# A change to a kernel

A Trainium2 kernel in raw Bass for eight cores. Each change is traced through the code before it is run; then its result is given, and at the end why.

## The reference

~~~python
import numpy as np
import jax
import jax.numpy as jnp
def _softmax(x, axis=-1):
    return jax.nn.softmax(x, axis=axis)
def _gelu(x):
    return jax.nn.gelu(x, approximate=True)
def _silu(x):
    return jax.nn.silu(x)
def _sigmoid(x):
    return jax.nn.sigmoid(x)
def _layernorm(x, axis=-1, eps=1e-05):
    m = jnp.mean(x, axis=axis, keepdims=True)
    v = jnp.var(x, axis=axis, keepdims=True)
    return (x - m) / jnp.sqrt(v + eps)
def _scatter_add(tgt, idx, src, axis=0):
    return tgt.at[idx].add(src)
def _segment_sum(src, seg, n):
    return jax.ops.segment_sum(src, seg, n)
kernel_name = 'mk_adj_preln_d2_adj_r2_20bb8a'
def setup_inputs(seed: int=0):
    np.random.seed(seed)
    _w = jnp.asarray
    def _rec_inputs():
        import jax
        import jax.numpy as jnp
        _gk = jax.random.key(seed)
        x = -0.0002928 + 1 * jax.random.normal(jax.random.fold_in(_gk, 1), (8, 1024, 128), jnp.float32)
        _a = jax.random.bernoulli(jax.random.fold_in(_gk, 2), 0.00195312, (1024, 1024))
        _a = jnp.logical_or(_a, jnp.swapaxes(_a, -1, -2))
        _a = jnp.logical_or(_a, jnp.eye(1024, dtype=bool))
        _af = _a.astype(jnp.float32)
        _af = _af * jax.random.uniform(jax.random.fold_in(_gk, 3), (1024, 1024), jnp.float32, 0.05, 1)
        adj = _af
        return (x, adj)
    x, adj = _rec_inputs()
    def _L0_gnn_setup():
        import jax, jax.numpy as jnp
        import numpy as np
        B, N, F_IN, F_OUT, K = (16, 1024, 128, 128, 3)
        def _scaled_laplacian(adj):
            n = adj.shape[0]
            A = adj * (1.0 - jnp.eye(n, dtype=adj.dtype))
            deg = A.sum(axis=1)
            safe = jnp.where(deg > 0, deg, 1.0)
            dinv = jnp.where(deg > 0, 1.0 / jnp.sqrt(safe), 0.0)
            return -(dinv[:, None] * A * dinv[None, :])
        key = jax.random.key(seed)
        k1, k2, k3, _ = jax.random.split(key, 4)
        x = jax.random.normal(k1, (B, N, F_IN), dtype=jnp.float32)
        adj = jax.random.uniform(k2, (N, N), dtype=jnp.float32)
        Ws = jax.random.normal(k3, (K, F_IN, F_OUT), dtype=jnp.float32) / np.float32(np.sqrt(F_IN))
        bias = jnp.zeros((F_OUT,), dtype=jnp.float32)
        return {'x': x, 'adj': adj, 'Ws': Ws, 'bias': bias}
    _L0_gnn_all = _L0_gnn_setup()
    _L0_gnn_in = {k: v for k, v in _L0_gnn_all.items() if k in ('Ws', 'bias')}
    del _L0_gnn_all
    def _L1_gnn_setup():
        import jax, jax.numpy as jnp
        import numpy as np
        from jax import lax
        CONV_ORDER = 3
        def _chebyshev(adj, x, order):
            def step(carry, _):
                nxt = jnp.einsum('ij,bjc->bic', adj, carry)
                return (nxt, nxt)
            _, xs = lax.scan(step, x, None, length=order)
            return jnp.moveaxis(xs, 0, -1)
        key = jax.random.key(seed)
        k1, k2, k3, k4 = jax.random.split(key, 4)
        B, E, C_in, C_out, K, n_adjs = (8, 2048, 128, 128, CONV_ORDER, 2)
        x_1 = jax.random.normal(k1, (B, E, C_in), dtype=jnp.float32)
        adj0 = jax.random.normal(k2, (E, E), dtype=jnp.float32) / np.sqrt(E)
        adj1 = jax.random.normal(k3, (E, E), dtype=jnp.float32) / np.sqrt(E)
        kdim = K * n_adjs + 1
        std = 1.414 * np.sqrt(2.0 / float((C_in + C_out) * kdim))
        weight_1 = std * jax.random.normal(k4, (C_in, C_out, kdim), dtype=jnp.float32)
        return {'x_1': x_1, 'adj0': adj0, 'adj1': adj1, 'weight_1': weight_1}
    _L1_gnn_all = _L1_gnn_setup()
    _L1_gnn_in = {k: v for k, v in _L1_gnn_all.items() if k in ('weight_1',)}
    del _L1_gnn_all
    return {'x': x, 'adj': adj, 'L0_gnn_Ws': _L0_gnn_in['Ws'], 'L0_gnn_bias': _L0_gnn_in['bias'], 'L1_gnn_weight_1': _L1_gnn_in['weight_1']}
def reference(x, adj, L0_gnn_Ws, L0_gnn_bias, L1_gnn_weight_1):
    import jax
    import jax.numpy as jnp
    def _L0_gnn_ref(x, adj, Ws, bias):
        import jax, jax.numpy as jnp
        import numpy as np
        B, N, F_IN, F_OUT, K = (16, 1024, 128, 128, 3)
        def _scaled_laplacian(adj):
            n = adj.shape[0]
            A = adj * (1.0 - jnp.eye(n, dtype=adj.dtype))
            deg = A.sum(axis=1)
            safe = jnp.where(deg > 0, deg, 1.0)
            dinv = jnp.where(deg > 0, 1.0 / jnp.sqrt(safe), 0.0)
            return -(dinv[:, None] * A * dinv[None, :])
        L = _scaled_laplacian(adj)
        Tx0 = x
        out = jnp.einsum('bnf,fo->bno', Tx0, Ws[0])
        Tx1 = jnp.einsum('mn,bnf->bmf', L, Tx0)
        out = out + jnp.einsum('bnf,fo->bno', Tx1, Ws[1])
        for k in range(2, K):
            Tx2 = 2.0 * jnp.einsum('mn,bnf->bmf', L, Tx1) - Tx0
            out = out + jnp.einsum('bnf,fo->bno', Tx2, Ws[k])
            Tx0, Tx1 = (Tx1, Tx2)
        return out + bias
    def _L1_gnn_ref(x_1, adj0, adj1, weight_1):
        import jax, jax.numpy as jnp
        import numpy as np
        from jax import lax
        CONV_ORDER = 3
        def _chebyshev(adj, x, order):
            def step(carry, _):
                nxt = jnp.einsum('ij,bjc->bic', adj, carry)
                return (nxt, nxt)
            _, xs = lax.scan(step, x, None, length=order)
            return jnp.moveaxis(xs, 0, -1)
        parts = [x_1[..., None], _chebyshev(adj0, x_1, CONV_ORDER), _chebyshev(adj1, x_1, CONV_ORDER)]
        x_all = jnp.concatenate(parts, axis=3)
        y_1 = jnp.einsum('bnik,iok->bno', x_all, weight_1)
        return y_1
    h = jnp.maximum(_layernorm(x, axis=-1), 0.0)
    x = x + _L0_gnn_ref(h, adj, L0_gnn_Ws, L0_gnn_bias)
    h = jnp.maximum(_layernorm(x, axis=-1), 0.0)
    x = x + _L1_gnn_ref(h, adj, adj, L1_gnn_weight_1)
    return x
_drawn_inputs = setup_inputs
def setup_inputs(seed=0):
    import zlib
    import numpy as np
    out = dict(_drawn_inputs(seed))
    spreads = {'L0_gnn_bias': (0.0, 0.1)}
    factors = {}
    for name, (base, spread) in spreads.items():
        noise = np.random.default_rng([zlib.crc32(name.encode()), seed]).standard_normal(out[name].shape)
        drawn = base * np.exp(spread * noise) if base else spread * noise
        out[name] = jnp.asarray(drawn.astype(out[name].dtype))
    for name, factor in factors.items():
        out[name] = (out[name] * factor).astype(out[name].dtype)
    return out
~~~

## The kernel

This version passes the check below.

~~~python
from contextlib import ExitStack
import concourse.bass as bass
from concourse import mybir
F32 = mybir.dt.float32
F16 = mybir.dt.float16
BF16 = mybir.dt.bfloat16
I32 = mybir.dt.int32
ALU = mybir.AluOpType
ACT = mybir.ActivationFunctionType
AX = mybir.AxisListType
CORES = 8
P = 128
EXPONENT = 0x7F800000
ONE_ULP = 1 << 23
BIAS = 127
LEAST_DEGREE = 2.0 ** -45
PART_LOG = 14
PART = 2.0 ** PART_LOG
H_SCALE = 2.0 ** 11
ONES_SCALE = 2.0 ** 30
ROW_ROOT = 32.5
EPS = 1e-5
SCALE_FIELD = 189
BATCHES = ((0, 1), (2,), (3,), (4, 5), (6, 7), (8,))
def build(nc, x, adj_t, w0, bias, w1, out):
    _, M, F = x.shape
    N = M * P
    HALF = N // 2
    Q = M // 2
    EXACT = (5, 6, 7)
    with ExitStack() as ctx:
        def sb(name, shape, dt=F32):
            return ctx.enter_context(nc.sbuf_tensor(name, shape, dt))
        def sem(name):
            return ctx.enter_context(nc.semaphore(name))
        A32 = sb("A32", [P, M, M, P])
        ATh = sb("ATh", [P, M, M, P], F16)
        ATl = sb("ATl", [P, M, M, P], F16)
        AZh = sb("AZh", [P, M, P], F16)
        AZl = sb("AZl", [P, M, P], F16)
        AZ32 = sb("AZ32", [P, len(EXACT), P])
        x_in = sb("x_in", [P, M, F])
        xb = sb("xb", [P, M, F])
        xn = sb("xn", [P, M, F])
        x2 = sb("x2", [P, M, F])
        R0 = sb("R0", [P, M, F])
        G = sb("G", [P, M, F])
        HW = sb("HW", [P, M, 2, F])
        HV = sb("HV", [P, M, 4, F])
        XV = sb("XV", [P, M, F])
        R = sb("R", [P, M, F])
        result = sb("result", [P, M, F])
        Zh = [sb(f"Zh{i}", [P, M, F], F16) for i in range(2)]
        Zl = [sb(f"Zl{i}", [P, M, F], F16) for i in range(2)]
        hTh = sb("hTh", [P, N], F16)
        hTl = sb("hTl", [P, N], F16)
        wcat = [sb("w0_in", [P, 3, F]), sb("w1_in", [P, 7, F])]
        NB = [3, 4]
        Wh = [sb(f"Wh{i}", [P, NB[i] * F], F16) for i in range(2)]
        Wl = [sb(f"Wl{i}", [P, NB[i] * F], F16) for i in range(2)]
        bias_b = sb("bias_b", [P, F])
        ident = sb("ident", [P, P])
        ident_bf = sb("ident_bf", [P, P], BF16)
        ones_bf = sb("ones_bf", [P, P], BF16)
        ones_16 = sb("ones_16", [P, 1], F16)
        ones_up = sb("ones_up", [P, 1])
        ones_rows_bf = sb("ones_rows_bf", [4, P], BF16)
        idle_src = sb("idle_src", [P, 4 * P], BF16)
        seed = sb("seed", [P, 1])
        first_root = sb("first_root", [P, 1])
        bn6 = sb("bn6", [P, M, 6])
        moments = sb("moments", [P, M, 2])
        var, sd, r0, nt, nt2, rstd, shift = (sb(n, [P, M]) for n in "var sd r0 nt nt2 rstd shift".split())
        gmax = sb("gmax", [P, M + 1])
        gmax_bf = gmax[:, :].bitcast(BF16).rearrange("p (m h) -> p m h", h=2)
        gpow, scale, back = (sb(n, [P, M + 1]) for n in "gpow scale back".split())
        deg_back = sb("deg_back", [P, M])
        root_in, root, positive, rinv0, rinv, d0, d1, d2, dp, dinv, dr2 = (
            sb(n, [P, M]) for n in "root_in root positive rinv0 rinv d0 d1 d2 dp dinv dr2".split())
        zw0, zrow1, alpha0, alpha1, ev2, ev3, ev4 = (
            sb(n, [P, M]) for n in "zw0 zrow1 alpha0 alpha1 ev2 ev3 ev4".split())
        squares = sb("squares", [P, 4])
        squares_bf = squares[:, :].bitcast(BF16).rearrange("p (m h) -> p m h", h=2)
        fpow, frinv = sb("fpow", [P, 1]), sb("frinv", [P, 1])
        bcols, bcolp = sb("bcols", [P, 4]), sb("bcolp", [P, 4])
        bmax, bdiag, bound = sb("bmax", [4, 1]), sb("bdiag", [4, 4], BF16), sb("bound", [P, 4])
        wscale1, wback0, wback1, k0, c1k, dmax_inv = (
            sb(n, [P, 1]) for n in "wscale1 wback0 wback1 k0 c1k dmax_inv".split())
        c0, c0inv, c1, c1inv, c2, c2inv, c3, c3inv, c4, c4inv, grow, growp, growi, q2, q2p, q2i = (
            sb(n, [P, 1]) for n in
            "c0 c0inv c1 c1inv c2 c2inv c3 c3inv c4 c4inv grow growp growi q2 q2p q2i".split())
        def bank(name):
            return ctx.enter_context(nc.psum_tensor(name, [P, 512], F32))
        psY = [bank("psY0"), bank("psY1")]
        psT = [bank("psT0"), bank("psT1")]
        psW = [bank(f"psW{i}") for i in range(4)]
        Y_BANKS = (psY[0], psY[1], psT[1], psW[0], psW[1], psW[2], psW[3], psT[0])
        deg_ps = psY[0][:, 0:M]
        total_ps = psY[1][:, 0:M + 1]
        f_ps = psY[1][:, M + 1:M + 2]
        x_landed = [sem(f"x_landed{a}") for a in range(2)]
        adj_landed = [sem(f"adj_landed{k}") for k in range(M)]
        (w0_landed, w1_landed, bias_landed, out_landed, consts, ident_made, dve_step, w0_ready, w1_ready,
         gram, gram_max, total, scaled, at_hi, at_lo, zd_hi, zd_lo, zd_exact,
         ln_var, ln_sd, ln_shift, xn_act, xn_pool, xn_dve, xT_done, hT_hi, hT_lo,
         w_hi, w_lo, w1_scaled, g_done, hw_done, hw_copied, g_copied, degrees, root_in_ready, root_ready, f_col, f_sum, z_scale,
         b_squares, b_roots, b_cols, b_row_ps, b_row, b_bc_ps, b_bound_read,
         z_hi, z_lo, y_done, r_made, r0_done, xb_done, x2_done, hv_ps, hv_copied, xv_made,
         result_made) = (sem(n) for n in """w0_landed w1_landed bias_landed out_landed consts ident_made dve_step w0_ready
         w1_ready gram gram_max total scaled at_hi at_lo zd_hi zd_lo zd_exact
         ln_var ln_sd ln_shift xn_act xn_pool xn_dve xT_done hT_hi hT_lo
         w_hi w_lo w1_scaled g_done hw_done hw_copied g_copied degrees root_in_ready root_ready f_col f_sum z_scale
         b_squares b_roots b_cols b_row_ps b_row b_bc_ps b_bound_read
         z_hi z_lo y_done r_made r0_done xb_done x2_done hv_ps hv_copied xv_made result_made""".split())
        def half(a):
            return slice(a * HALF, (a + 1) * HALF)
        def node_tile(t):
            return slice(t * P, (t + 1) * P)
        def tiles(a):
            return range(a * Q, (a + 1) * Q)
        def in_bank(t):
            return slice((t % Q) * F, (t % Q + 1) * F)
        def g_tile(t):
            return psW[t // Q][:, in_bank(t)]
        def y_tile(p, t):
            if p == 2:
                return Y_BANKS[Q + t // 2][:, t % 2 * F:(t % 2 + 1) * F]
            return Y_BANKS[t][:, 0:F]
        def slot(r):
            return r + 1
        def batch_of(r):
            return [i for i, b in enumerate(BATCHES) if slot(r) in b][0]
        def y_count(p, t):
            return p * M + t + 1
        def z_ready(p, k):
            return p * M + k + 1
        def r_count(p, t):
            return {0: 0, 2: M, 3: 2 * M}[p] + t + 1
        def upper_half(ap):
            return ap.bitcast(BF16).rearrange("p (i h) -> p i h", h=2)[:, :, 1]
        block = ctx.enter_context(nc.Block())
        @block.sync
        def _(sp):
            sp.dma_start(x_in[:, 0:Q, :], x[:, 0:Q, :]).then_inc(x_landed[0], 16)
            sp.dma_start(wcat[0][:, :, :], w0).then_inc(w0_landed, 16)
            sp.dma_start(A32[:, 0, :, :].rearrange("p k i -> p (k i)"), adj_t[0]).then_inc(adj_landed[0], 16)
            sp.dma_start(x_in[:, Q:M, :], x[:, Q:M, :]).then_inc(x_landed[1], 16)
            for r in range(1, M):
                sp.dma_start(A32[:, r, :, :].rearrange("p k i -> p (k i)"), adj_t[r]).then_inc(adj_landed[r], 16)
            sp.dma_start(bias_b[:, :], bias.partition_broadcast(P)).then_inc(bias_landed, 16)
            sp.dma_start(wcat[1][:, :, :], w1).then_inc(w1_landed, 16)
            for t in range(M):
                sp.wait_ge(result_made, t + 1)
                sp.dma_start(out[t], result[:, t, :]).then_inc(out_landed, 16)
            sp.wait_ge(out_landed, 16 * M)
        @block.gpsimd
        def _(pool):
            nc.gpsimd.memset(ident[:, :], 0.0).then_inc(ident_made, 1)
            pool.wait_ge(ident_made, 1)
            nc.gpsimd.affine_select(out=ident[:, :], in_=ident[:, :], compare_op=ALU.not_equal, fill=1.0, base=0,
                                    pattern=[[-1, P]], channel_multiplier=1).then_inc(ident_made, 1)
            def zero_diagonal(out_ap, in_ap, done):
                nc.gpsimd.affine_select(out=out_ap, in_=in_ap, compare_op=ALU.not_equal, fill=0.0, base=0,
                                        pattern=[[-1, P]], channel_multiplier=1).then_inc(done, 1)
            def zero_hi(r):
                pool.wait_ge(at_hi, r + 1)
                zero_diagonal(AZh[:, r, :], ATh[:, r, r, :], zd_hi)
            def zero_lo(r):
                pool.wait_ge(at_lo, r + 1)
                zero_diagonal(AZl[:, r, :], ATl[:, r, r, :], zd_lo)
            def zero_exact(r):
                pool.wait_ge(adj_landed[r], 16)
                zero_diagonal(AZ32[:, EXACT.index(r), :], A32[:, r, r, :], zd_exact)
            pool.wait_ge(w0_landed, 16)
            nc.gpsimd.tensor_tensor(wcat[0][:, 1, :], wcat[0][:, 1, :], wcat[0][:, 0, :], ALU.subtract).then_inc(w0_ready, 1)
            pool.wait_ge(w0_ready, 1)
            nc.gpsimd.tensor_scalar(wcat[0][:, 0, :], wcat[0][:, 0, :], 2.0, 1.0, ALU.mult, ALU.mult).then_inc(w0_ready, 1)
            pool.wait_ge(ln_shift, 1)
            for t in (2, 3, 6, 7):
                nc.gpsimd.tensor_scalar(xn[:, t, :], x_in[:, t, :], rstd[:, t:t + 1], shift[:, t:t + 1],
                                        ALU.mult, ALU.add).then_inc(xn_pool, 1)
            zero_hi(0)
            zero_lo(0)
            zero_hi(1)
            zero_lo(1)
            zero_hi(2)
            zero_exact(5)
            zero_lo(2)
            zero_hi(3)
            zero_exact(6)
            zero_lo(3)
            zero_hi(4)
            zero_exact(7)
            zero_lo(4)
            pool.wait_ge(w1_landed, 16)
            nc.gpsimd.tensor_tensor(wcat[1][:, 0:3, :], wcat[1][:, 0:3, :], wcat[1][:, 4:7, :], ALU.add).then_inc(w1_ready, 1)
            for r in EXACT:
                zero_hi(r)
                zero_lo(r)
            pool.wait_ge(bias_landed, 16)
            for a in range(2):
                pool.wait_ge(x_landed[a], 16)
                nc.gpsimd.tensor_tensor(xb[:, a * Q:(a + 1) * Q, :], x_in[:, a * Q:(a + 1) * Q, :],
                                        bias_b[:, :].unsqueeze(1).broadcast_to([P, Q, F]), ALU.add).then_inc(xb_done, 1)
            for a in range(2):
                pool.wait_ge(hw_copied, 2 * (a + 1))
                pool.wait_ge(xb_done, a + 1)
                nc.gpsimd.tensor_tensor(R0[:, a * Q:(a + 1) * Q, :], xb[:, a * Q:(a + 1) * Q, :],
                                        HW[:, a * Q:(a + 1) * Q, 0, :], ALU.add).then_inc(r0_done, 1)
            for a in range(2):
                pool.wait_ge(ln_shift, 2 + a)
                t = tiles(a)[3]
                nc.gpsimd.tensor_scalar(xn[:, t, :], x2[:, t, :], rstd[:, t:t + 1], shift[:, t:t + 1],
                                        ALU.mult, ALU.add).then_inc(xn_pool, 1)
            for t in range(M):
                pool.wait_ge(x2_done, t + 1)
                pool.wait_ge(hv_copied, t + 1)
                nc.gpsimd.tensor_tensor(XV[:, t, :], x2[:, t, :], HV[:, t, 3, :], ALU.add).then_inc(xv_made, 1)
        @block.scalar
        def _(act):
            def deviation(call, s):
                act.wait_ge(ln_var, call + 1)
                nc.scalar.activation(sd[:, s], var[:, s], ACT.Sqrt).then_inc(ln_sd, 1)
            def normalise(call, src, ts):
                act.wait_ge(ln_shift, call + 1)
                for t in ts:
                    nc.scalar.activation(xn[:, t, :], src[:, t, :], ACT.Identity, scale=rstd[:, t:t + 1],
                                         bias=shift[:, t:t + 1]).then_inc(xn_act, 1)
            def adjacency_hi(r):
                act.wait_ge(adj_landed[r], 16)
                act.wait_ge(scaled, batch_of(r) + 1)
                nc.scalar.activation(ATh[:, r, :, :], A32[:, r, :, :], ACT.Copy,
                                     scale=scale[:, slot(r):slot(r) + 1]).then_inc(at_hi, 1)
            def transposed_hi(call, ps):
                act.wait_ge(xT_done, call + 1)
                nc.scalar.activation(hTh[:, half(call % 2)], ps[:, :], ACT.Relu).then_inc(hT_hi, 1)
            def weights_hi(layer, s):
                nc.scalar.activation(Wh[layer][:, :], wcat[layer][:, 0:NB[layer], :].rearrange("p k o -> p (k o)"),
                                     ACT.Copy, scale=s).then_inc(w_hi, 1)
            def split_hi(p, k, src, s):
                nc.scalar.activation(Zh[p % 2][:, k, :], src, ACT.Copy, scale=s).then_inc(z_hi, 1)
            def hw_to_sbuf(i):
                act.wait_ge(hw_done, i + 1)
                ps = psW[2 + i % 2][:, :].rearrange("p (t w f) -> p t w f", t=2, w=2)
                nc.scalar.activation(HW[:, 2 * i:2 * i + 2, :, :], ps, ACT.Copy, scale=wback0[:, :]).then_inc(hw_copied, 1)
            def hv_to_sbuf(t):
                act.wait_ge(hv_ps, t + 1)
                nc.scalar.activation(HV[:, t, :, :].rearrange("p v f -> p (v f)"), psY[t % 2][:, :], ACT.Copy,
                                     scale=wback1[:, :]).then_inc(hv_copied, 1)
            act.wait_ge(consts, 6)
            nc.scalar.activation(first_root[:, :], seed[:, :], ACT.Sqrt)
            act.wait_ge(ident_made, 2)
            nc.scalar.activation(ident_bf[:, :], ident[:, :], ACT.Copy).then_inc(ident_made, 1)
            adjacency_hi(0)
            deviation(0, slice(0, M))
            act.wait_ge(w0_ready, 2)
            weights_hi(0, scale[:, 0:1])
            normalise(0, x_in, (0, 1, 4, 5))
            adjacency_hi(1)
            transposed_hi(0, psW[2])
            adjacency_hi(2)
            transposed_hi(1, psW[3])
            for r in range(3, M - 1):
                adjacency_hi(r)
            act.wait_ge(root_in_ready, 1)
            nc.scalar.activation(root[:, :], root_in[:, :], ACT.Sqrt).then_inc(root_ready, 1)
            for a in range(2):
                act.wait_ge(g_done, (a + 1) * Q)
                nc.scalar.activation(G[:, a * Q:(a + 1) * Q, :].rearrange("p t f -> p (t f)"), psW[a][:, :], ACT.Copy,
                                     scale=wback0[:, :]).then_inc(g_copied, 1)
            act.wait_ge(z_scale, 1)
            for k in range(M):
                act.wait_ge(g_copied, k // Q + 1)
                split_hi(0, k, G[:, k, :], zw0[:, k:k + 1])
            adjacency_hi(M - 1)
            for i in range(Q):
                hw_to_sbuf(i)
            act.wait_ge(b_squares, 1)
            nc.scalar.activation(bcols[:, :], squares[:, :], ACT.Sqrt).then_inc(b_roots, 1)
            act.wait_ge(z_scale, 2)
            for t in range(M):
                act.wait_ge(r_made, r_count(0, t))
                split_hi(1, t, R[:, t, :], zrow1[:, t:t + 1])
            act.wait_ge(w1_scaled, 1)
            act.wait_ge(w1_ready, 1)
            weights_hi(1, wscale1[:, :])
            deviation(1, slice(0, Q))
            normalise(1, x2, tiles(0)[:1])
            transposed_hi(2, psT[1])
            act.wait_ge(z_scale, 3)
            hv_to_sbuf(0)
            deviation(2, slice(Q, M))
            act.wait_ge(hv_copied, 1)
            split_hi(2, 0, HV[:, 0, 0, :], c2[:, :])
            hv_to_sbuf(1)
            normalise(2, x2, tiles(1)[:1])
            act.wait_ge(hv_copied, 2)
            split_hi(2, 1, HV[:, 1, 0, :], c2[:, :])
            for t in range(2, M):
                hv_to_sbuf(t)
                if t == 2:
                    transposed_hi(3, psW[0])
                act.wait_ge(hv_copied, t + 1)
                split_hi(2, t, HV[:, t, 0, :], c2[:, :])
            for p, s in ((3, c3), (4, c4)):
                for t in range(M):
                    act.wait_ge(r_made, r_count(p - 1, t))
                    split_hi(p, t, R[:, t, :], s[:, :])
        @block.tensor
        def _(pe):
            def norm_transposes(call, ps):
                for t in tiles(call % 2):
                    last = nc.tensor.transpose(ps[:, in_bank(t)], xn[:, t, :], ident[:, :])
                last.then_inc(xT_done, 1)
            def gram_of(blocks, ps):
                for i, b in enumerate(blocks):
                    last = nc.tensor.matmul(ps, upper_half(b), upper_half(b), start=(i == 0), stop=(i == len(blocks) - 1))
                return last
            def gram_bank(s):
                b = [i for i, batch in enumerate(BATCHES) if s in batch][0]
                i = BATCHES[b].index(s)
                return psT[b % 2][:, i * P:(i + 1) * P]
            def adjacency_gram(r):
                pe.wait_ge(adj_landed[r], 16)
                gram_of([A32[:, r, k, :] for k in range(M)], gram_bank(slot(r))).then_inc(gram, 1)
            def batch_total(b):
                pe.wait_ge(gram_max, b + 1)
                s = slice(BATCHES[b][0], BATCHES[b][-1] + 1)
                nc.tensor.matmul(total_ps[:, s], ones_bf[:, :], gmax_bf[:, s, 1], start=True, stop=True).then_inc(total, 1)
            def weight_products(out_ps, h_tile, w, layer):
                h, l = hTh[:, node_tile(h_tile)], hTl[:, node_tile(h_tile)]
                nc.tensor.matmul(out_ps, h, Wh[layer][:, w], start=True, stop=False)
                nc.tensor.matmul(out_ps, h, Wl[layer][:, w], start=False, stop=False)
                return nc.tensor.matmul(out_ps, l, Wh[layer][:, w], start=False, stop=True)
            def split_degrees(r):
                pe.wait_ge(at_hi, r + 1)
                pe.wait_ge(at_lo, r + 1)
                others = [k for k in range(M) if k != r]
                for part in (ATh, ATl):
                    for k in others:
                        nc.tensor.matmul(deg_ps[:, r:r + 1], part[:, r, k, :], ones_16[:, :],
                                         start=(part is ATh and k == others[0]), stop=False)
                pe.wait_ge(zd_hi, r + 1)
                nc.tensor.matmul(deg_ps[:, r:r + 1], AZh[:, r, :], ones_16[:, :], start=False, stop=False)
                pe.wait_ge(zd_lo, r + 1)
                nc.tensor.matmul(deg_ps[:, r:r + 1], AZl[:, r, :], ones_16[:, :], start=False, stop=True).then_inc(degrees, 1)
            def exact_degrees(r):
                pe.wait_ge(adj_landed[r], 16)
                others = [k for k in range(M) if k != r]
                for k in others:
                    nc.tensor.matmul(deg_ps[:, r:r + 1], A32[:, r, k, :], ones_up[:, :], start=(k == others[0]), stop=False)
                pe.wait_ge(zd_exact, EXACT.index(r) + 1)
                nc.tensor.matmul(deg_ps[:, r:r + 1], AZ32[:, EXACT.index(r), :], ones_up[:, :], start=False,
                                 stop=True).then_inc(degrees, 1)
            def keep_clock_up(ps, n):
                for _ in range(n):
                    nc.tensor.matmul(ps[:, :], ident_bf[:, :], idle_src[:, :], start=True, stop=True)
            def first_products(t):
                weight_products(g_tile(t), t, slice(0, F), 0).then_inc(g_done, 1)
            def second_products(i):
                for t in (2 * i, 2 * i + 1):
                    last = weight_products(psW[2 + i % 2][:, t % 2 * 2 * F:(t % 2 + 1) * 2 * F], t, slice(F, 3 * F), 0)
                last.then_inc(hw_done, 1)
            def adjacency(p, t, k):
                if p < 2 and k == t:
                    return AZh[:, t, :], AZl[:, t, :]
                return ATh[:, t, k, :], ATl[:, t, k, :]
            def bank_free(p, t):
                if p == 0:
                    if t in (3, 4):
                        pe.wait_ge(g_copied, 2)
                    elif t in (5, 6):
                        pe.wait_ge(hw_copied, Q)
                    elif t == 7:
                        pe.wait_ge(b_bound_read, 1)
                elif p == 1:
                    pe.wait_ge(r_made, r_count(0, t))
                elif p == 2:
                    if t % 2 == 0:
                        pe.wait_ge(x2_done, t // 2 + Q + 1)
                elif p == 3:
                    if t < Q:
                        pe.wait_ge(hv_copied, M)
                        pe.wait_ge(hT_lo, 4)
                    else:
                        pe.wait_ge(r_made, r_count(2, (t - Q) * 2 + 1))
                else:
                    pe.wait_ge(r_made, r_count(3, t))
            def product(p, t, ks):
                z, zl = Zh[p % 2], Zl[p % 2]
                if ks[0] == 0:
                    bank_free(p, t)
                if p == 0 and ks[0] == 0:
                    pe.wait_ge(at_hi, t + 1)
                    pe.wait_ge(at_lo, t + 1)
                    pe.wait_ge(zd_hi, t + 1)
                    pe.wait_ge(zd_lo, t + 1)
                for k in ks:
                    first = k == 0 and (p != 2 or t % 2 == 0)
                    h, l = adjacency(p, t, k)
                    pe.wait_ge(z_hi, z_ready(p, k))
                    nc.tensor.matmul(y_tile(p, t), h, z[:, k, :], start=first, stop=False)
                    nc.tensor.matmul(y_tile(p, t), l, z[:, k, :], start=False, stop=False)
                    pe.wait_ge(z_lo, z_ready(p, k))
                    last = nc.tensor.matmul(y_tile(p, t), h, zl[:, k, :], start=False,
                                            stop=(k == M - 1 and (p != 2 or t % 2 == 1)))
                    if k == M - 1:
                        last.then_inc(y_done, 1)
            def hv_products(t):
                if t >= 2:
                    pe.wait_ge(hv_copied, t - 1)
                pe.wait_ge(w_lo, 2)
                pe.wait_ge(hT_lo, 3 + t // Q)
                weight_products(psY[t % 2][:, :], t, slice(0, 4 * F), 1).then_inc(hv_ps, 1)
            def column_of_product(k):
                for t in range(M):
                    product(2, t, [k])
            pe.wait_ge(ident_made, 3)
            pe.wait_ge(consts, 6)
            pe.wait_ge(w0_ready, 2)
            gram_of([wcat[0][:, i, :] for i in range(NB[0])], gram_bank(0)).then_inc(gram, 1)
            adjacency_gram(0)
            batch_total(0)
            adjacency_gram(1)
            batch_total(1)
            pe.wait_ge(xn_act, 2)
            pe.wait_ge(xn_pool, 2)
            norm_transposes(0, psW[2])
            pe.wait_ge(xn_act, 4)
            pe.wait_ge(xn_pool, 4)
            norm_transposes(1, psW[3])
            adjacency_gram(2)
            batch_total(2)
            adjacency_gram(3)
            split_degrees(0)
            adjacency_gram(4)
            batch_total(3)
            adjacency_gram(5)
            split_degrees(1)
            exact_degrees(5)
            adjacency_gram(6)
            batch_total(4)
            split_degrees(2)
            exact_degrees(6)
            adjacency_gram(7)
            split_degrees(3)
            batch_total(5)
            exact_degrees(7)
            split_degrees(4)
            pe.wait_ge(w_lo, 1)
            pe.wait_ge(hT_lo, 1)
            for t in tiles(0):
                first_products(t)
            pe.wait_ge(hT_lo, 2)
            for t in tiles(1):
                first_products(t)
            pe.wait_ge(f_col, 1)
            nc.tensor.matmul(f_ps, ones_bf[:, :], squares_bf[:, 1:2, 1], start=True, stop=True).then_inc(f_sum, 1)
            second_products(0)
            second_products(1)
            keep_clock_up(psT[1], 2)
            for k in range(M):
                for t in (0, 1):
                    product(0, t, [k])
            pe.wait_ge(w1_ready, 1)
            gram_of([wcat[1][:, i, :] for i in range(NB[1])], psT[0][:, 0:P]).then_inc(gram, 1)
            product(0, 2, range(M))
            product(0, 3, range(M))
            pe.wait_ge(hw_copied, 1)
            second_products(2)
            pe.wait_ge(hw_copied, 2)
            second_products(3)
            product(0, 4, range(M))
            product(0, 5, range(M))
            pe.wait_ge(b_cols, 1)
            nc.tensor.matmul(psT[0][0:4, 0:P], upper_half(bcolp[:, :]), ident_bf[:, :], start=True,
                             stop=True).then_inc(b_row_ps, 1)
            product(0, 6, range(Q))
            pe.wait_ge(b_row, 1)
            nc.tensor.matmul(psT[0][:, 0:4], ones_rows_bf[:, :], bdiag[:, :], start=True, stop=True).then_inc(b_bc_ps, 1)
            product(0, 6, range(Q, M))
            product(0, 7, range(M))
            for t in (0, 1):
                product(1, t, range(M - 2))
            for t in (0, 1):
                product(1, t, range(M - 2, M))
            for t in range(2, M - 2):
                product(1, t, range(M))
            product(1, M - 2, range(Q))
            pe.wait_ge(xn_act, 5)
            pe.wait_ge(xn_dve, 1)
            pe.wait_ge(xn_pool, 5)
            norm_transposes(2, psT[1])
            product(1, M - 2, range(Q, M))
            product(1, M - 1, range(M))
            hv_products(0)
            hv_products(1)
            hv_products(2)
            column_of_product(0)
            hv_products(3)
            pe.wait_ge(xn_act, 6)
            pe.wait_ge(xn_dve, 2)
            pe.wait_ge(xn_pool, 6)
            norm_transposes(3, psW[0])
            column_of_product(1)
            column_of_product(2)
            hv_products(4)
            hv_products(5)
            column_of_product(3)
            hv_products(6)
            hv_products(7)
            for t in range(M):
                product(2, t, range(Q, M))
            for p in (3, 4):
                for t in (0, 1):
                    product(p, t, range(M - 2))
                for t in (0, 1):
                    product(p, t, range(M - 2, M))
                for t in range(2, M):
                    product(p, t, range(M))
        @block.vector
        def _(dve):
            steps = [0]
            def step(instruction):
                instruction.then_inc(dve_step, 1)
                steps[0] += 1
                return steps[0]
            def tile_statistics(t, src, made=0):
                if made:
                    dve.wait_ge(x2_done, made)
                return step(nc.vector.bn_stats(bn6[:, t, :], src[:, t, :]))
            def norm_variance(ts, statistics):
                for t, n in zip(ts, statistics):
                    dve.wait_ge(dve_step, n)
                    last = nc.vector.bn_aggr(moments[:, t, :], bn6[:, t, :])
                dve.wait_ge(dve_step, step(last))
                s = slice(ts[0], ts[-1] + 1)
                nc.vector.tensor_scalar(var[:, s], moments[:, s, 1], EPS, None, ALU.add).then_inc(ln_var, 1)
            def norm_factors(call, s):
                dve.wait_ge(ln_sd, call + 1)
                n = step(nc.vector.reciprocal(r0[:, s], sd[:, s]))
                dve.wait_ge(dve_step, n)
                n = step(nc.vector.tensor_tensor(nt[:, s], r0[:, s], var[:, s], ALU.mult))
                dve.wait_ge(dve_step, n)
                n = step(nc.vector.scalar_tensor_tensor(nt2[:, s], nt[:, s], -0.5 * H_SCALE, r0[:, s], ALU.mult, ALU.mult))
                dve.wait_ge(dve_step, n)
                n = step(nc.vector.scalar_tensor_tensor(rstd[:, s], nt2[:, s], 1.5 * H_SCALE, r0[:, s], ALU.add, ALU.mult))
                dve.wait_ge(dve_step, n)
                nc.vector.scalar_tensor_tensor(shift[:, s], moments[:, s, 0], -1.0, rstd[:, s], ALU.mult,
                                               ALU.mult).then_inc(ln_shift, 1)
            def normalise(src, ts):
                for t in ts:
                    last = nc.vector.tensor_scalar(xn[:, t, :], src[:, t, :], moments[:, t, 0:1], rstd[:, t:t + 1],
                                                   ALU.subtract, ALU.mult)
                last.then_inc(xn_dve, 1)
            def transposed_lo(call, ps):
                h = half(call % 2)
                dve.wait_ge(hT_hi, call + 1)
                nc.vector.scalar_tensor_tensor(hTl[:, h], ps[:, :], 0.0, hTh[:, h], ALU.max, ALU.subtract).then_inc(hT_lo, 1)
            def power_of_two(out_ap, in_ap):
                return step(nc.vector.tensor_scalar(out_ap.bitcast(I32), in_ap.bitcast(I32), EXPONENT, None, ALU.bitwise_and))
            def half_exponent(out_ap, in_ap):
                return step(nc.vector.tensor_scalar(out_ap.bitcast(I32), in_ap.bitcast(I32), 1, EXPONENT,
                                                    ALU.logical_shift_right, ALU.bitwise_and))
            def inverse_power(out_ap, pow_ap, log):
                return nc.vector.tensor_scalar(out_ap.bitcast(I32), pow_ap.bitcast(I32), -1.0,
                                               float((2 * BIAS + log) * ONE_ULP), ALU.mult, ALU.add)
            def inverse_root(out_ap, half_ap, log):
                return nc.vector.tensor_scalar(out_ap.bitcast(I32), half_ap.bitcast(I32), -1.0,
                                               float((SCALE_FIELD + log) * ONE_ULP), ALU.mult, ALU.add)
            def batch_maximum(b):
                dve.wait_ge(gram, BATCHES[b][-1] + 1)
                n = len(BATCHES[b])
                s = slice(BATCHES[b][0], BATCHES[b][-1] + 1)
                nc.vector.tensor_reduce(gmax[:, s], psT[b % 2][:, 0:n * P].rearrange("p (m i) -> p m i", m=n), AX.X,
                                        ALU.max).then_inc(gram_max, 1)
            def batch_scale(b):
                dve.wait_ge(total, b + 1)
                s = slice(BATCHES[b][0], BATCHES[b][-1] + 1)
                n = half_exponent(gpow[:, s], total_ps[:, s])
                dve.wait_ge(dve_step, n)
                inverse_root(scale[:, s], gpow[:, s], PART_LOG).then_inc(scaled, 1)
                return n
            def adjacency_lo(r):
                dve.wait_ge(at_hi, r + 1)
                nc.vector.scalar_tensor_tensor(ATl[:, r, :, :], A32[:, r, :, :], scale[:, slot(r):slot(r) + 1],
                                               ATh[:, r, :, :], ALU.mult, ALU.subtract).then_inc(at_lo, 1)
            def weights_lo(layer, s):
                dve.wait_ge(w_hi, layer + 1)
                nc.vector.scalar_tensor_tensor(Wl[layer][:, :], wcat[layer][:, 0:NB[layer], :].rearrange("p k o -> p (k o)"),
                                               s, Wh[layer][:, :], ALU.mult, ALU.subtract).then_inc(w_lo, 1)
            def split_lo(p, k, src, s):
                nc.vector.scalar_tensor_tensor(Zl[p % 2][:, k, :], src, s, Zh[p % 2][:, k, :], ALU.mult,
                                               ALU.subtract).then_inc(z_lo, 1)
            nc.vector.memset(seed[:, :], 1.0).then_inc(consts, 1)
            nc.vector.memset(ones_bf[:, :], 1.0).then_inc(consts, 1)
            nc.vector.memset(ones_16[:, :], 1.0).then_inc(consts, 1)
            nc.vector.memset(ones_up[:, :], ONES_SCALE).then_inc(consts, 1)
            nc.vector.memset(ones_rows_bf[:, :], 1.0).then_inc(consts, 1)
            nc.vector.memset(idle_src[:, :], 0.0).then_inc(consts, 1)
            step(nc.vector.memset(deg_back[:, EXACT[0]:M], 1.0 / ONES_SCALE))
            dve.wait_ge(x_landed[0], 16)
            statistics = [tile_statistics(t, x_in) for t in tiles(0)]
            batch_maximum(0)
            dve.wait_ge(x_landed[1], 16)
            statistics += [tile_statistics(t, x_in) for t in tiles(1)[:2]]
            batch_scale(0)
            statistics += [tile_statistics(t, x_in) for t in tiles(1)[2:]]
            norm_variance(range(M), statistics)
            batch_maximum(1)
            norm_factors(0, slice(0, M))
            batch_scale(1)
            adjacency_lo(0)
            batch_maximum(2)
            dve.wait_ge(scaled, 1)
            weights_lo(0, scale[:, 0:1])
            batch_scale(2)
            adjacency_lo(1)
            batch_maximum(3)
            transposed_lo(0, psW[2])
            batch_scale(3)
            adjacency_lo(2)
            transposed_lo(1, psW[3])
            batch_maximum(4)
            adjacency_lo(3)
            batch_scale(4)
            batch_maximum(5)
            adjacency_lo(4)
            n_last_power = batch_scale(5)
            dve.wait_ge(dve_step, n_last_power)
            to_back = float((2 * BIAS - SCALE_FIELD - PART_LOG) * ONE_ULP)
            n_back = step(nc.vector.tensor_scalar(back[:, :].bitcast(I32), gpow[:, :].bitcast(I32), to_back, None, ALU.add))
            nc.vector.tensor_scalar(k0[:, :], scale[:, 0:1], 1 / 16, 2.0 ** 40, ALU.mult, ALU.min)
            dve.wait_ge(dve_step, n_back)
            n = step(nc.vector.tensor_scalar(deg_back[:, 0:EXACT[0]], back[:, 1:1 + EXACT[0]], 1.0, None, ALU.mult))
            n_wback = step(nc.vector.tensor_scalar(wback0[:, :], back[:, 0:1], 1 / H_SCALE, None, ALU.mult))
            dve.wait_ge(degrees, M)
            dve.wait_ge(dve_step, n_wback)
            nc.vector.scalar_tensor_tensor(root_in[:, :], deg_ps, LEAST_DEGREE, deg_back[:, :], ALU.max,
                                           ALU.mult).then_inc(root_in_ready, 1)
            n_pos = step(nc.vector.tensor_scalar(positive[:, :], deg_ps, 0.0, None, ALU.is_gt))
            dve.wait_ge(root_in_ready, 1)
            n = step(nc.vector.reciprocal(rinv0[:, :], root_in[:, :]))
            dve.wait_ge(dve_step, n)
            n_rinv = step(nc.vector.tensor_tensor(rinv[:, :], rinv0[:, :], positive[:, :], ALU.mult))
            dve.wait_ge(dve_step, n_rinv)
            nc.vector.tensor_reduce(squares[:, 1:2], rinv[:, :], AX.X, ALU.max).then_inc(f_col, 1)
            dve.wait_ge(root_ready, 1)
            n = step(nc.vector.reciprocal(d0[:, :], root[:, :]))
            dve.wait_ge(dve_step, n)
            n = step(nc.vector.tensor_tensor(d1[:, :], d0[:, :], root_in[:, :], ALU.mult))
            n_dp = step(nc.vector.tensor_tensor(dp[:, :], d0[:, :], positive[:, :], ALU.mult))
            dve.wait_ge(dve_step, n)
            n = step(nc.vector.scalar_tensor_tensor(d2[:, :], d1[:, :], -0.5, d0[:, :], ALU.mult, ALU.mult))
            dve.wait_ge(f_sum, 1)
            n_f = half_exponent(fpow[:, :], f_ps)
            dve.wait_ge(dve_step, n)
            n_d = step(nc.vector.scalar_tensor_tensor(dinv[:, :], d2[:, :], 1.5, dp[:, :], ALU.add, ALU.mult))
            dve.wait_ge(dve_step, n_f)
            n = step(inverse_root(frinv[:, :], fpow[:, :], 0))
            dve.wait_ge(dve_step, n)
            nc.vector.tensor_scalar(zw0[:, :], dinv[:, :], frinv[:, :], k0[:, :], ALU.mult, ALU.mult).then_inc(z_scale, 1)
            n_c0 = step(nc.vector.tensor_scalar(c0[:, :], frinv[:, :], k0[:, :], None, ALU.mult))
            n_2 = step(nc.vector.tensor_tensor(dr2[:, :], rinv[:, :], gmax[:, 1:M + 1], ALU.mult))
            nc.vector.tensor_reduce(squares[:, 0:1], gmax[:, 1:M + 1], AX.X, ALU.max)
            dve.wait_ge(dve_step, n_c0)
            n_c0 = step(inverse_power(c0inv[:, :], c0[:, :], 0))
            dve.wait_ge(dve_step, n_2)
            n_sq = step(nc.vector.tensor_reduce(squares[:, 2:3], dr2[:, :], AX.X, ALU.max))
            dve.wait_ge(dve_step, n_c0)
            n_alpha = step(nc.vector.scalar_tensor_tensor(alpha0[:, :], dinv[:, :], c0inv[:, :], back[:, 1:M + 1],
                                                          ALU.mult, ALU.mult))
            for k in range(M):
                dve.wait_ge(z_hi, z_ready(0, k))
                split_lo(0, k, G[:, k, :], zw0[:, k:k + 1])
            for r in EXACT:
                adjacency_lo(r)
            dve.wait_ge(gram, M + 2)
            dve.wait_ge(dve_step, n_sq)
            nc.vector.tensor_reduce(squares[:, 3:4], psT[0][:, 0:P], AX.X, ALU.max).then_inc(b_squares, 1)
            dve.wait_ge(dve_step, n_alpha)
            def first_sum(t):
                dve.wait_ge(y_done, t + 1)
                dve.wait_ge(hw_copied, t // 2 + 1)
                nc.vector.scalar_tensor_tensor(R[:, t, :], y_tile(0, t), alpha0[:, t:t + 1], HW[:, t, 1, :],
                                               ALU.mult, ALU.subtract).then_inc(r_made, 1)
            def first_lo(t):
                dve.wait_ge(r_made, r_count(0, t))
                dve.wait_ge(z_hi, z_ready(1, t))
                split_lo(1, t, R[:, t, :], zrow1[:, t:t + 1])
            first_sum(0)
            dve.wait_ge(b_roots, 1)
            nc.vector.tensor_scalar(bcolp[:, :].bitcast(I32), bcols[:, :].bitcast(I32), EXPONENT, None,
                                    ALU.bitwise_and).then_inc(b_cols, 1)
            first_sum(1)
            dve.wait_ge(b_row_ps, 1)
            n = step(nc.vector.tensor_reduce(bmax[:, :], psT[0][0:4, 0:P], AX.X, ALU.max))
            dve.wait_ge(dve_step, n)
            nc.vector.tensor_scalar(bdiag[:, :], ident_bf[0:4, 0:4], bmax[:, :], None, ALU.mult).then_inc(b_row, 1)
            first_sum(2)
            dve.wait_ge(b_bc_ps, 1)
            nc.vector.tensor_scalar(bound[:, :], psT[0][:, 0:4], 2.0, 2.0 ** -60, ALU.mult, ALU.max).then_inc(b_bound_read, 1)
            dve.wait_ge(b_bound_read, 1)
            n = step(nc.vector.tensor_scalar(grow[:, :], bound[:, 1:2], bound[:, 2:3], None, ALU.mult))
            n_inv = step(inverse_power(dmax_inv[:, :], bound[:, 1:2], 0))
            dve.wait_ge(dve_step, n)
            n = step(nc.vector.tensor_scalar(grow[:, :], grow[:, :], ROW_ROOT, 1.0, ALU.mult, ALU.add))
            dve.wait_ge(dve_step, n)
            n = power_of_two(growp[:, :], grow[:, :])
            n_w = step(inverse_power(wscale1[:, :], bound[:, 3:4], PART_LOG + 1))
            dve.wait_ge(dve_step, n)
            n = step(inverse_power(growi[:, :], growp[:, :], -1))
            dve.wait_ge(dve_step, n_inv)
            n_2 = step(nc.vector.tensor_scalar(c1k[:, :], dmax_inv[:, :], k0[:, :], None, ALU.mult))
            dve.wait_ge(dve_step, n)
            dve.wait_ge(dve_step, n_2)
            n = step(nc.vector.tensor_scalar(c1[:, :], c1k[:, :], growi[:, :], None, ALU.mult))
            dve.wait_ge(dve_step, n)
            nc.vector.tensor_scalar(zrow1[:, :], dinv[:, :], c1[:, :], None, ALU.mult).then_inc(z_scale, 1)
            n_c1 = step(inverse_power(c1inv[:, :], c1[:, :], 0))
            for t in range(3, 6):
                first_sum(t)
            for t in range(3):
                first_lo(t)
            first_sum(6)
            for t in range(3, 6):
                first_lo(t)
            first_sum(7)
            for t in range(6, M):
                first_lo(t)
            nc.vector.tensor_scalar(wback1[:, :], bound[:, 3:4], 0.5 / (PART * H_SCALE), None, ALU.mult)
            dve.wait_ge(dve_step, n_w)
            nc.vector.tensor_scalar(q2[:, :], bound[:, 0:1], ROW_ROOT, 1.0, ALU.mult, ALU.add).then_inc(w1_scaled, 1)
            n = step(nc.vector.tensor_scalar(c2inv[:, :], bound[:, 3:4], 16 / PART, None, ALU.mult))
            dve.wait_ge(w1_scaled, 1)
            n_q = power_of_two(q2p[:, :], q2[:, :])
            dve.wait_ge(dve_step, n_c1)
            n_alpha = step(nc.vector.scalar_tensor_tensor(alpha1[:, :], dinv[:, :], c1inv[:, :], back[:, 1:M + 1],
                                                          ALU.mult, ALU.mult))
            dve.wait_ge(dve_step, n)
            n = step(inverse_power(c2[:, :], c2inv[:, :], 0))
            nc.vector.tensor_scalar(ev2[:, :], back[:, 1:M + 1], c2inv[:, :], None, ALU.mult)
            dve.wait_ge(dve_step, n_q)
            n_q = step(inverse_power(q2i[:, :], q2p[:, :], -1))
            n_3 = step(nc.vector.tensor_scalar(c3inv[:, :], c2inv[:, :], q2p[:, :], 2.0, ALU.mult, ALU.mult))
            dve.wait_ge(dve_step, n)
            dve.wait_ge(dve_step, n_q)
            n = step(nc.vector.tensor_scalar(c3[:, :], c2[:, :], q2i[:, :], None, ALU.mult))
            dve.wait_ge(dve_step, n_3)
            n_4 = step(nc.vector.tensor_scalar(c4inv[:, :], c3inv[:, :], q2p[:, :], 2.0, ALU.mult, ALU.mult))
            nc.vector.tensor_scalar(ev3[:, :], back[:, 1:M + 1], c3inv[:, :], None, ALU.mult)
            dve.wait_ge(dve_step, n)
            nc.vector.tensor_scalar(c4[:, :], c3[:, :], q2i[:, :], None, ALU.mult).then_inc(z_scale, 1)
            dve.wait_ge(dve_step, n_4)
            n_ev = step(nc.vector.tensor_scalar(ev4[:, :], back[:, 1:M + 1], c4inv[:, :], None, ALU.mult))
            weights_lo(1, wscale1[:, :])
            def second_state(t):
                dve.wait_ge(y_done, y_count(1, t))
                nc.vector.scalar_tensor_tensor(x2[:, t, :], y_tile(1, t), alpha1[:, t:t + 1], R0[:, t, :],
                                               ALU.mult, ALU.add).then_inc(x2_done, 1)
                return tile_statistics(t, x2, t + 1)
            def hv_lo(t):
                dve.wait_ge(hv_copied, t + 1)
                dve.wait_ge(z_hi, z_ready(2, t))
                split_lo(2, t, HV[:, t, 0, :], c2[:, :])
            dve.wait_ge(dve_step, n_alpha)
            dve.wait_ge(r0_done, 2)
            norm_variance(tiles(0), [second_state(t) for t in tiles(0)])
            norm_factors(1, slice(0, Q))
            normalise(x2, tiles(0)[1:3])
            statistics = [second_state(t) for t in tiles(1)[:2]]
            transposed_lo(2, psT[1])
            statistics += [second_state(t) for t in tiles(1)[2:]]
            norm_variance(tiles(1), statistics)
            norm_factors(2, slice(Q, M))
            normalise(x2, tiles(1)[1:3])
            dve.wait_ge(z_scale, 3)
            hv_lo(0)
            hv_lo(1)
            transposed_lo(3, psW[0])
            for t in range(2, M):
                hv_lo(t)
            dve.wait_ge(dve_step, n_ev)
            for p, v, ev, s in ((2, 1, ev2, c3), (3, 2, ev3, c4)):
                for t in range(M):
                    dve.wait_ge(y_done, y_count(p, t // 2 * 2 + 1 if p == 2 else t))
                    nc.vector.scalar_tensor_tensor(R[:, t, :], y_tile(p, t), ev[:, t:t + 1], HV[:, t, v, :], ALU.mult,
                                                   ALU.add).then_inc(r_made, 1)
                    if t > 0:
                        dve.wait_ge(z_hi, z_ready(p + 1, t - 1))
                        split_lo(p + 1, t - 1, R[:, t - 1, :], s[:, :])
                dve.wait_ge(z_hi, z_ready(p + 1, M - 1))
                split_lo(p + 1, M - 1, R[:, M - 1, :], s[:, :])
            for t in range(M):
                dve.wait_ge(y_done, y_count(4, t))
                dve.wait_ge(xv_made, t + 1)
                nc.vector.scalar_tensor_tensor(result[:, t, :], y_tile(4, t), ev4[:, t:t + 1], XV[:, t, :], ALU.mult,
                                               ALU.add).then_inc(result_made, 1)
_INS = ["x", "adj", "L0_gnn_Ws", "L0_gnn_bias", "L1_gnn_weight_1"]
def kernel(**inputs):
    import numpy as _np
    import concourse.bacc as _bacc
    from concourse import mybir as _mybir
    from concourse.bass_utils import run_bass_kernel_spmd as _run
    nc = _bacc.Bacc("TRN2", target_bir_lowering=False, num_devices=1)
    a = {n: _np.asarray(inputs[n]) for n in _INS}
    B, N, F = a["x"].shape
    M = N // P
    a["x"] = a["x"].reshape(B, M, P, F).transpose(0, 2, 1, 3)
    a["adj"] = a["adj"].reshape(M, P, M, P).transpose(0, 3, 2, 1)
    a["L0_gnn_Ws"] = a["L0_gnn_Ws"][[2, 0, 1]].transpose(1, 0, 2)
    a["L1_gnn_weight_1"] = a["L1_gnn_weight_1"].transpose(0, 2, 1)[:, [3, 2, 1, 0, 6, 5, 4]]
    a = {n: _np.ascontiguousarray(v) for n, v in a.items()}
    args = []
    for name in _INS:
        shape = a[name].shape[1:] if name == "x" else a[name].shape
        args.append(nc.dram_tensor(f"in_{name}_dram", shape, _mybir.dt.from_np(a[name].dtype), kind="ExternalInput").ap())
    args.append(nc.dram_tensor("out_0_dram", (M, P, F), _mybir.dt.float32, kind="ExternalOutput").ap())
    build(nc, *args)
    maps = [{f"in_{n}_dram": a[n][c] if n == "x" else a[n] for n in _INS} for c in range(CORES)]
    r = _run(nc, maps, core_ids=list(range(CORES)))
    return _np.stack([r.results[c]["out_0_dram"].reshape(N, F) for c in range(CORES)])
~~~

## The check

Each version is built for the chip and then run in the instruction-level simulator with its race detector on. The run must end, and the outputs must be finite and agree with the reference within bounds. A version can fail by a data race, a semaphore race, a deadlock, NaN or inf, wrong values, a read of memory that it has not written, or a refusal by the build. The simulator fills memory that was never written with NaN and refuses most reads of bytes that still belong to an earlier tile.

## Change 1, to the kernel above

~~~diff
--- before.py
+++ after.py
@@ -731,7 +731,7 @@
             nc.vector.tensor_scalar(wback1[:, :], bound[:, 3:4], 0.5 / (PART * H_SCALE), None, ALU.mult)
             dve.wait_ge(dve_step, n_w)
             nc.vector.tensor_scalar(q2[:, :], bound[:, 0:1], ROW_ROOT, 1.0, ALU.mult, ALU.add).then_inc(w1_scaled, 1)
-            n = step(nc.vector.tensor_scalar(c2inv[:, :], bound[:, 3:4], 16 / PART, None, ALU.mult))
+            n = step(nc.vector.tensor_scalar(c2inv[:, :], bound[:, 3:4], 0.25 / PART, None, ALU.mult))
             dve.wait_ge(w1_scaled, 1)
             n_q = power_of_two(q2p[:, :], q2[:, :])
             dve.wait_ge(dve_step, n_c1)
~~~

### Trace

1. The diff has one hunk. On the vector queue, `c2inv` is now `bound[:, 3:4]` times `0.25 / PART` rather than `16 / PART`. The buffer is still [P,1] fp32, and the `step` count, waits and semaphores are unchanged. The readers of `c2inv` are `c2`, `ev2`, `c3inv`, and through these `c3`, `c4inv`, `ev3`, `c4` and `ev4`.

2. Does ordering or legality move? The instruction is the same `tensor_scalar` with another fp32 immediate. `n` still gates `c2` through `dve.wait_ge(dve_step, n)`, and `z_scale` still reaches 3 after `c4`. No race or deadlock can come from a constant.

3. Does the algebra stay consistent? `inverse_power(c2, c2inv, 0)` computes 254·2^23 minus the field, which is the exact reciprocal of a power of two. `ev2` multiplies by `c2inv`, so the scale is undone exactly. 0.25/2^14 = 2^-16 is a power of two, and so is `bound`. `c3inv` is `c2inv·q2p·2` and `c3` is `c2·q2i`, with `q2i` = 1/(2·q2p), so they remain reciprocal. Only the range of the fp16 parts remains in question.

4. What is `bound[:, 3]`? The w1 gram sums four blocks in `wcat[1][:, 0:4]`. Three of them are sums of two weights (`wcat[1][:, 0:3]` plus `4:7`) and one is single. The weight std is 1.414·sqrt(2/(256·7)) = 0.0472, variance 0.00223. A diagonal entry is about 128·(3·0.00446 + 0.00223) = 2.0, with a spread of about 0.13 over columns, so the maximum is about 2.3. Its root is about 1.5. The `EXPONENT` mask gives 1, and `bound` multiplies by 2.0, giving 2.
   Check by `wscale1`: 2^15/2 = 2^14. `wback1` is 2·0.5/(2^14·2^11) = 2^-25, which undoes 2^14 and 2^11. This is consistent.

5. `c2` before: c2inv = 2·16/2^14 = 2^-9, c2 = 2^9. A normalised row has norm at most sqrt(128) = 11.3, below 16, so |HV| ≤ 16·bound and HV·c2 ≤ 2^14. That fits fp16, whose largest finite value is 65504.
   `c2` after: c2inv = 2·0.25/2^14 = 2^-15, c2 = 2^15. The guaranteed limit becomes 2^20, and overflow begins at |HV| ≈ 2.0.

6. Do the actual values of `HV[:, t, 0, :]` reach 2.0? Slot 0 is the combined weight (index 3 plus index 6), element variance 0.00446. `h` is the relu of a layernorm, second moment about 0.5. The variance of HV is about 128·0.5·0.00446 = 0.286, std 0.53. The threshold 2.0 is about 3.7 sigma. Each core holds 1024·128 = 131072 such values, so about two dozen exceed it per core, and the largest is near 2.5 or more. Columns with larger norms or sums lengthen the tail. 2.5·32768 = 81920, above 65504.

7. Where does it land? `split_hi(2, t, HV[:, t, 0, :], c2[:, :])` writes `Zh[0]`, declared `F16`, by `ACT.Copy` with that scale. Tile 0 has 16384 values, so about three exceed; over tiles 0 to 7 an excess is all but certain. An fp16 conversion of 81920 gives inf. `split_lo` then forms 81920 − inf = −inf in `Zl[0]`.
   Product 2 multiplies `ATh` by `Zh`, and many entries of the sparse adjacency are zero, so 0·inf is NaN. The NaN spreads through that feature column, then R, pass 3 and pass 4 to `result`.

8. Could the conversion clamp at 65504 instead? Then `split_lo` would hold 81920 − 65504 = 16416, which fits fp16, and the pair would nearly recover the value. The Trainium skill does not say how ScalarE rounds an fp16 overflow; an IEEE conversion gives inf. This is the one escape.

9. Later passes: `q2` is 32.5·bound0 + 1. With bound0 of 2 or 4, q2p is 64 or 128 and q2i is 2^-7 or 2^-8, so c3 is about 2^8 or 2^7. R of order ten stays near 2560, so pass 3 does not overflow by itself. Pass 4 is smaller still. The fault is confined to pass 2.

10. Weighing: ordering, space and legality are untouched, and the scaling cancels exactly. The fp16 split at c2 = 2^15 leaves its range on every core, on any schedule. The forecast is inf in `Zh[0]`, then NaN in the output.

Verdict before the run: it produces NaN or inf (chance of passing: 6 in 100).

### Result

The version produced NaN or inf.

~~~text
NonfiniteError: Zh0 has 2 nonfinite elements, 0.01220703125%
~~~

## Trying a fix

Steps 5 to 7 found this: `0.25 / PART` makes `c2` 2^15, so `HV[:, t, 0, :]` beyond about 2.0 overflows fp16 `Zh0`. The message's 2 elements at 0.01220703125% fit one tile of 16384. The factor must keep the row-norm limit inside fp16.

~~~diff
--- before.py
+++ after.py
@@ -732,5 +732,5 @@
             dve.wait_ge(dve_step, n_w)
             nc.vector.tensor_scalar(q2[:, :], bound[:, 0:1], ROW_ROOT, 1.0, ALU.mult, ALU.add).then_inc(w1_scaled, 1)
-            n = step(nc.vector.tensor_scalar(c2inv[:, :], bound[:, 3:4], 0.25 / PART, None, ALU.mult))
+            n = step(nc.vector.tensor_scalar(c2inv[:, :], bound[:, 3:4], 4 / PART, None, ALU.mult))
             dve.wait_ge(w1_scaled, 1)
             n_q = power_of_two(q2p[:, :], q2[:, :])
~~~

With `4 / PART`, c2 is 2^11, still four times the original scale. A row norm of 11.3 and a column norm of at most 2 limit the scaled HV to about 46300, below 65504. Passes 3 and 4 keep that limit, since `q2p` times 2 covers the growth of each. The factor is a power of two, so it cancels exactly, and no wait or count moves. The remaining risk is an unseen second fault, which is small. Chance of passing: 97 in 100.

The patched version passed the check.

The pass confirms that `4 / PART` keeps this input's values in fp16; it does not prove the row-norm limit for other inputs, and the patched version was not run on a chip. The patch cures the fault. It gives up a factor of 16 of the 64 by which the change raised `c2`. By the forecast's own arithmetic `2 / PART` would break the limit.

## Why change 1 failed

The rule comes from the code: what `split_hi` stores in `Zh[0]`, declared `F16`, must stay below about 65520 in magnitude, where rounding to fp16 becomes inf. Before the change, `16 / PART` protected the line: a normalised row's norm lies below 16, which kept the scaled value within 2^14.

On a chip the values leave fp16 range too, but whether ScalarE gives inf or clamps there is not settled here, and so neither is the harm.

The trace in hindsight. Steps 5 and 6 decided it, and they hold: the limit of about 2.0 for HV, set against a tail of 3.7 sigma. Recounted, 2.0/0.534 is 3.74 sigma, a two-sided share of about 1.8e-4, which gives about 24 values per core and 3 per tile.

Step 8's doubt, a clamp at 65504, is settled for the simulator, which produced nonfinite elements; for a chip it stays open. Step 7's later chain, −inf in `Zl[0]` and NaN through the product, is not shown by the run. Step 9's "R of order ten" rests on a guess. Step 6's "near 2.5 or more" rests on an assumed tail; a plain Gaussian would put the largest near 2.4, still above the limit.

The patched version passed with only the factor altered, which bears out that the range of this scale was the fault.

To carry over. When a change alters a power-of-two scale ahead of an fp16 split, exact cancellation by its inverse proves nothing about range: multiply the new scale by the largest operand the code guarantees, and by the tail expected over all elements, and compare with 65504.
